# A change to a kernel

A Trainium2 kernel in raw Bass. Each change is traced through the code before it is run; then its result is given, and at the end why.

## The inputs

The reference program's inputs, by name, type and shape:

~~~text
x: float32 [4, 512, 288]
cond_1152: float32 [4, 288]
L0_cond_P: float32 [288, 64]
L0_cond_W: float32 [2016, 288]
L0_cond_b: float32 [2016]
L1_cond_W_qkv: float32 [288, 864]
L1_cond_b_qkv: float32 [864]
L1_cond_W_proj: float32 [288, 288]
L1_cond_b_proj: float32 [288]
L1_cond_W_fc1: float32 [288, 1152]
L1_cond_b_fc1: float32 [1152]
L1_cond_W_fc2: float32 [1152, 288]
L1_cond_b_fc2: float32 [288]
L1_cond_W_ada: float32 [288, 1728]
L1_cond_b_ada: float32 [1728]
L2_cond_w_qkv: float32 [288, 864]
L2_cond_b_qkv: float32 [864]
L2_cond_w_proj: float32 [288, 288]
L2_cond_b_proj: float32 [288]
L2_cond_qn_g: float32 [18]
L2_cond_qn_b: float32 [18]
L2_cond_kn_g: float32 [18]
L2_cond_kn_b: float32 [18]
L2_cond_w1: float32 [288, 1152]
L2_cond_b1: float32 [1152]
L2_cond_w2: float32 [1152, 288]
L2_cond_b2: float32 [288]
L2_cond_w_ada: float32 [288, 1728]
L2_cond_b_ada: float32 [1728]
L3_cond_w_adaln: float32 [288, 1728]
L3_cond_b_adaln: float32 [1728]
L3_cond_w_qkv: float32 [288, 864]
L3_cond_b_qkv: float32 [864]
L3_cond_w_proj: float32 [288, 288]
L3_cond_b_proj: float32 [288]
L3_cond_w_gate: float32 [288, 4]
L3_cond_w1: float32 [4, 288, 1152]
L3_cond_b1: float32 [4, 1152]
L3_cond_w2: float32 [4, 1152, 288]
L3_cond_b2: float32 [4, 288]
~~~

## The kernel

This version passes the check below. Parts that the changes do not touch are left out, as marked.

~~~python
from contextlib import ExitStack
import numpy as np
import concourse.bass as bass
from concourse import mybir
F32 = mybir.dt.float32
F32R = mybir.dt.float32r
ALU = mybir.AluOpType
ACT = mybir.ActivationFunctionType
AX = mybir.AxisListType.X
B, N, C = 4, 512, 288
H, HD = 16, 18
FF = 4 * C
D = 64
LAYERS = 3
EXPERTS = (1, 1, 4)
TT = N // 128
FT = FF // 128
# ... lines 18 to 30 left out
EBASE = [sum(EXPERTS[:l]) for l in range(LAYERS + 1)]
# ... lines 32 to 34 left out
def ticks():
    seq = [("p", 0, i, 0) for i in range(PTICKS)]
    starts_a, starts_m = [], []
    for l in range(LAYERS):
# ... lines 39 to 46 left out
for _l in range(LAYERS):
    PIECES += [("w1", _l, 0, c) for c in range(3)] + [("w2", _l, 0, c) for c in range(3)]
    if _l + 1 < LAYERS:
        PIECES += [("wq", _l + 1, 0, c) for c in range(3)]
for _e in range(1, EXPERTS[-1]):
    PIECES += [("w1", LAYERS - 1, _e, c) for c in range(3)] + [("w2", LAYERS - 1, _e, c) for c in range(3)]
# ... lines 53 to 56 left out
def attention_window(l, b):
    y, z, y2 = b + 1, b - 1, b + 2
    out = [(0, "agate", l, b, 0)]
# ... lines 60 to 65 left out
    proj = (6, 8, 10, 16) if l != 1 else (7, 13, 16, 19)
    if z >= 0:
        out += [(proj[t], "proj", l, z, t) for t in range(TT)]
    if y < B:
        out += [(t, "place", l, y, g) for g, t in enumerate((8, 16, 26 if l == 1 else 24, 32))]
        if l != 1:
            out += [(t, "qk", l, y, j) for j, t in enumerate((2, 4, 12, 19, 26))]
            out += [(t, "v", l, y, k) for k, t in enumerate((14, 21, 22, 24))]
        else:
            for k, t in enumerate((0, 2, 3, 5)):
                out += [(t, "tok", l, y, TT + k), (t + 2, "var", l, y, TT + k)]
            out += [(7, "root", l, y, 1), (9, "inverse", l, y, 1)]
            out += [(t, "qk", l, y, j) for j, t in enumerate((4, 6, 12, 23, 28))]
            out += [(t, "v", l, y, k) for k, t in enumerate((10, 11, 14, 15))]
    if y2 < B:
        out += [(4 + t, "stats1", l, y2, t) for t in range(TT)]
        out += [(12 if l == 1 else 20, "mean1", l, y2, 0)]
        out += [(t, "ln1", l, y2, c) for c, t in enumerate((18, 20, 21) if l == 1 else (27, 28, 30))]
        if l == 1:
            for k, t in enumerate((24, 26, 27, 29)):
                out += [(t, "tok", l, y2, k), (t + 2, "var", l, y2, k)]
            out += [(31, "root", l, y2, 0), (33, "inverse", l, y2, 0)]
    if b == 0:
        out += [(2, "wp", l, 0, 0)] if l > 0 else []
    if b == 1:
        out += [(2, "mlpc", l, 0, 0)]
    if b == B - 1:
        out += [(2 + t, "stats2", l, 0, t) for t in range(TT)] + [(12, "mean2", l, 0, 0)]
        out += [(t, "ln2", l, 0, c) for c, t in enumerate((19, 21, 23))]
        first = PIECE["w1", l, 0, 0]
        out += [(t, "load", l, first + q, 0) for q, t in enumerate((0, 0, 5, 9, 13, 17))]
        out += [(4 + 4 * q, "split", l, first + q, 0) for q in range(6)]
        if l + 1 < LAYERS:
            out += [(t, "load", l, PIECE["wq", l + 1, 0, 0] + q, 0) for q, t in enumerate((21, 26))]
        else:
            out += [(10, "wg", l, 0, 0)]
    return out
def leaving(l):
    out = [(2, "out", l, STEPS - 1, 0), (4, "turn", l, STEPS - 1, 0)]
    out += [(6 + 2 * t, "proj", l, B - 1, t) for t in range(TT)] + [(15, "b2", l, 0, 0)]
    out += [(t // 2, "stats2", l, 1, t) for t in range(TT)] + [(2, "mean2", l, 1, 0)]
    return out + [(t, "ln2", l, 1, c) for c, t in enumerate((9, 11, 13))]
def dense_window(l, v):
    n = l + 1
    out = [(4, "fin", l, v - 1, 0)] if v > 0 else []
    if v == 0:
        out += leaving(l)
        out += [(8, "load", l, PIECE["wq", n, 0, 2], 0)]
        for c in range(3):
            out += [(4 + 5 * c, "centre", n, c, 0)] if n == 1 else []
            out += [(5 + 5 * c, "split", n, PIECE["wq", n, 0, c], 0)]
        out += [(17, "bias", n, 0, 0)]
    if v == 1:
        out += [(0, "ones", n, 0, 0)]
        out += [(t // 2, "stats2", l, 2, t) for t in range(TT)] + [(2, "mean2", l, 2, 0)]
        out += [(t, "ln2", l, 2, c) for c, t in enumerate((7, 9, 11))]
        out += [(10 + t // 2, "stats1", n, 0, t) for t in range(TT)] + [(12, "mean1", n, 0, 0)]
        out += [(t, "ln1", n, 0, c) for c, t in enumerate((17, 19, 21))]
    if v == 2:
        out += [(0, "vones", n, 0, 0)]
        out += [(t // 2, "stats2", l, 3, t) for t in range(TT)] + [(3, "mean2", l, 3, 0)]
        if n != 1:
            out += [(t, "ln2", l, 3, c) for c, t in enumerate((8, 10, 12))]
            out += [(t, "qk", n, 0, j) for j, t in enumerate((5, 7, 9, 13, 15))]
            out += [(t, "place", n, 0, g) for g, t in enumerate((9, 11))]
            out += [(16, "v", n, 0, 0), (17, "v", n, 0, 1)]
            out += [(14 + w, "warm", n, w, 0) for w in range(4)]
        else:
            out += [(t, "ln2", l, 3, c) for c, t in enumerate((10, 12, 14))]
            for k, t in enumerate((5, 6, 7, 8, 9, 11, 13, 15)):
                out += [(t, "tok", n, 0, k), (t + 2, "var", n, 0, k)]
            out += [(10, "root", n, 0, 0), (12, "inverse", n, 0, 0), (17, "root", n, 0, 1), (19, "inverse", n, 0, 1)]
            out += [(16, "qk", n, 0, 0), (17, "qk", n, 0, 1)]
            out += [(t, "place", n, 0, g) for g, t in enumerate((20, 25))]
    if v == 3:
        if n != 1:
            out += [(0, "v", n, 0, 2), (1, "v", n, 0, 3)]
            out += [(w - 4, "warm", n, w, 0) for w in range(4, 16)]
            out += [(6, "max", n, 0, 0)]
            out += [(5 + t // 2, "stats1", n, 1, t) for t in range(TT)] + [(7, "mean1", n, 1, 0)]
            out += [(t, "ln1", n, 1, c) for c, t in enumerate((12, 14, 16))]
        else:
            out += [(t, "v", n, 0, t) for t in range(TT)]
            out += [(t, "qk", n, 0, j) for j, t in ((2, 5), (3, 7), (4, 8))]
            out += [(3 + w, "warm", n, w, 0) for w in range(16)]
            out += [(13, "max", n, 0, 0)]
            out += [(3 + t // 2, "stats1", n, 1, t) for t in range(TT)] + [(5, "mean1", n, 1, 0)]
            out += [(t, "ln1", n, 1, c) for c, t in enumerate((10, 11, 12))]
            for k, t in enumerate((15, 16, 17, 18)):
                out += [(t, "tok", n, 1, k), (t + 2, "var", n, 1, k)]
            out += [(20, "root", n, 1, 0), (22, "inverse", n, 1, 0)]
        out += [(21, "fin", l, 3, 0)]
        out += [(18, "place", n, 0, 2), (18, "place", n, 0, 3)]
    return out
def expert_window(l, v):
    e, b = divmod(v, B)
    out = [(4, "fin", l, v - 1, 0)] if v > 0 else []
    if v == 0:
        out += leaving(l)
    if e == 0:
        out += [(3, "gate", l, b, 0), (5, "gexp", l, b, 0), (7, "weigh", l, b, 0)]
        if 0 < b < B - 1:
            out += [(5 + t // 2, "stats2", l, b + 1, t) for t in range(TT)] + [(7, "mean2", l, b + 1, 0)]
            out += [(t, "ln2", l, b + 1, c) for c, t in enumerate((12, 14, 16))]
    if e + 1 < EXPERTS[l]:
        first = PIECE["w1", l, e + 1, 0]
        if b > 0:
            for q, t in enumerate((6, 12)):
                n = first + 2 * (b - 1) + q
                out += [(t - 6, "load", l, n, 0), (t, "split", l, n, 0)]
    if v == EXPERTS[l] * B - 1:
        out += [(21, "fin", l, v, 0)]
    return out
def opening():
    out = [(0, "ones", 0, 0, 0), (0, "vones", 0, 0, 0)]
    out += [(2 + g, "onerow", 0, 0, g) for g in range(4)]
    for b, (t, u) in enumerate(((0, 1), (2, 3), (6, 7), (9, 10))):
        out += [(t, "ym", 0, b, 0), (u, "l0", 0, b, 0)]
# ... lines 184 to 193 stand in the diff
    out += [(t, "warm", 0, w, 0) for w, t in enumerate((15, 15, 16, 17, 18, 19, 20, 21, 24, 25, 26, 27, 28, 29, 30, 31))]
    out += [(t, "ln1", 0, 1, c) for c, t in enumerate((26, 28, 30))]
    return out + [(23, "max", 0, 0, 0)]
def items():
    out = [(t, *key) for t, *key in opening()]
    for l in range(LAYERS):
        for b in range(B):
            out += [(AT[l] + 32 * b + t, *key) for t, *key in attention_window(l, b)]
        for v in range(B * EXPERTS[l]):
            rows = dense_window(l, v) if EXPERTS[l] == 1 else expert_window(l, v)
            out += [(MT[l] + 2 * FT * v + t, *key) for t, *key in rows]
    out += [(t + 3, "scale", l, b, 1 + (kind == "mean2")) for t, kind, l, b, k in out if kind in ("mean1", "mean2")]
    return sorted(out, key=lambda x: x[0])
ITEMS = items()
ON_BANK = ("ln1", "ln2", "qk", "tok", "v", "max", "proj", "gate")
def number(kinds):
    return {tuple(key): n for n, key in enumerate(key for t, *key in ITEMS if key[0] in kinds)}
MISC = number(ON_BANK)
HELD = number(("ln1", "ln2", "qk"))
HELD_KEYS = list(HELD)
NORM = number(("mean1", "mean2"))
NORM_KEYS = list(NORM)
QKS = number(("qk",))
# ... lines 217 to 224 stand in the diff
    if s >= 2:
        return 3 + (16 * (s - 2) + i) % 3
    if l == 0 and s == 0:
        return (5, 6, 0, 1, 2)[i % 5]
    return 5 + i % 2
def row_room(l, s, i):
    k = 16 * s + i
# ... lines 232 to 244 stand in the diff
    for t, *key in ITEMS:
        if key[0] in LAG[engine]:
            out[min(t + LAG[engine][key[0]], len(TICKS) - 1)].append(tuple(key))
    return out
def query_unit(i):
    return i // 8, 1 - i % 2, i % 8 // 2
def key_unit(u):
    return u % 4 // 2, u % 2, u // 4
def build(nc, a, out):
    with ExitStack() as ctx:
        start = nc.sbuf_base + (-nc.sbuf_base) % 32
        def at(offset, name, shape, dt=F32):
            return nc.alloc_sbuf_tensor_at(name, shape, dt, offset=start + offset)
        ps = ctx.enter_context(nc.psum_tensor("ps", [128, 8, 512], F32))
        sk_rows = nc.dram_tensor("sk_rows", (B, SKP), F32)
        gate_rows = nc.dram_tensor("gate_rows", (LAYERS, B, 2, C), F32).ap()
        heads_t = nc.dram_tensor("heads_t", (B, 2 * H, 2, HD, N), F32).ap()
        o_w1, o_w2, o_qk, o_stage, o_wq, o_v, o_hq, o_ot, o_pr, o_raw, o_wp, o_rest = (
            0, 23040, 43776, 76544, 84736, 102016, 112256, 122496, 134784, 151168, 161408, 166016)
        W1 = [at(o_w1, "W1a", [128, 5, FF], F32R), at(o_qk, "W1b", [128, 5, FF], F32R)]
        W2 = [at(o_w2, "W2a", [128, 2, FT, C], F32R), at(o_qk + 23040, "W2b", [128, 2, FT, C], F32R)]
        QK = at(o_qk, "QK", [128, 4, 2, 2, N], F32R)
        stage = at(o_stage, "stage", [126, 2, 2, N], F32R)
        WQ = at(o_wq, "WQ", [128, 5, 3 * C], F32R)
        V = at(o_v, "V", [128, 2, TT, 320])
        HQ = at(o_hq, "HQ", [128, 5, N], F32R)
        HQ0 = at(o_ot, "HQ0", [128, 5, N], F32R)
        oT = at(o_ot, "oT", [128, 5, N])
        oTok = at(o_ot + 10240, "oTok", [128, 16, 32])
        Pr = at(o_pr, "Pr", [128, 2, 4, N])
        G = at(o_pr, "G", [128, 3, 2, N], F32R)
        g32 = at(o_pr + 12288, "g32", [128, 2, N])
# ... lines 277 to 297 left out
        ada = rest("ada", [128, LAYERS, 3, 4, B])
# ... lines 299 to 308 left out
        agate = rest("agate", [128, 2, C])
# ... lines 310 to 340 left out
        arow = at(o_w1 + 20736, "arow", [B, 2, C])
# ... lines 342 to 379 left out
        ada_in = [sem(f"ada_in{l}") for l in range(LAYERS)]
# ... lines 381 to 493 left out
        def target(kind, l, i):
            return hq(i) if kind == "ln1" else hm(l, i)
        def hq_over(l, b):
            ends = [("v", l, b, TT - 1), ("tok", l, b, 2 * TT - 1) if l == 1 else ("qk", l, b, QT - 1)]
            return max(MISC[k] for k in ends) + 1
        def proj_over(l, b):
            return MISC["proj", l, b, TT - 1] + 1
# ... lines 501 to 517 left out
        def _(sp):
# ... lines 519 to 527 left out
            for l in range(LAYERS):
# ... lines 529 to 531 left out
                return src.broadcast_to([128, C])
            def load_piece(n):
                kind, l, e, c = PIECES[n]
                if n >= 2:
                    sp.wait_ge(raw_lo, n - 1)
                if kind == "w1" and l == 1 and c == 0:
                    sp.wait_ge(misc_full, MISC["qk", 1, B - 1, QT - 1] + 1)
                dst, landed = raw[:, n % 2, :], raw_in[n % 2]
                if kind == "w2":
                    k = 3 * c
                    sp.dma_start(dst[:, 0:3 * C].rearrange("p (t c) -> p t c", c=C),
                                 a[f"w2_{l}"][e, 128 * k:128 * (k + 3), :].rearrange("(t p) c -> p t c", p=128)).then_inc(landed, 16)
                    return
                src, cols = (a["w_qkv"][l], 3 * C) if kind == "wq" else (a[f"w1_{l}"][e], FF)
                if c < 2:
                    sp.dma_start(dst[:, 0:cols], src[128 * c:128 * c + 128, :]).then_inc(landed, 16)
                    return
                for r in range(3):
                    sp.dma_start(dst[32 * r:32 * r + 32, 0:cols], src[256:C, :]).then_inc(landed, 16)
                if kind == "wq":
                    sp.dma_start(dst[BROW:BROW + 2, 0:cols], a["b_qkv"][l:l + 1, :].broadcast_to([2, cols])).then_inc(landed, 16)
            load_piece(0)
            load_piece(1)
            sp.dma_start(WP[:, :, :], a["w_proj"][0]).then_inc(wp_in, 16)
            sp.dma_start(qkcol[:, :, :], a["qkcol"]).then_inc(col_in, 16)
            sp.wait_ge(skew_ev, 4)
            sp.dma_start(sk_rows.ap(), skrow[:, :]).then_inc(skew_out, 16)
            sp.wait_ge(skew_out, 16)
            sp.dma_start(Up[0:32, :, :], bass.AP(sk_rows, 0, [[62, 32], [SKP, B], [1, D]])).then_inc(skew_in, 16)
            sp.wait_ge(consts, 9)
            sp.dma_start(Up[32:64, :, 32:64], bass.AP(sk_rows, 64, [[62, 32], [SKP, B], [1, 32]])).then_inc(skew_in, 16)
            load_piece(2)
            def gate_row(l, v):
# ... lines 565 to 572 stand in the diff
                key = ("qk", l, b, j)
                sp.wait_ge(low_done, HELD[key] + 1)
                z, n = QKS[key] % 2, QROWS[j] // HD
                for part in range(2):
                    sp.dma_start(heads_t[b, 7 * j:7 * j + n, part],
                                 stage[0:QROWS[j], z, part, :].bitcast(F32)).then_inc(heads_out[j], 16)
            def place(l, b, g):
                for j in range(8 * g // 7, (8 * g + 7) // 7 + 1):
                    sp.wait_ge(heads_out[j], 32 * (B * l + b + 1))
                if b > 0:
                    sp.wait_ge(b_full, 16 * (STEPS * l + 4 * (b - 1) + g + 1))
                elif l > 0:
                    sp.wait_ge(b_full, 16 * STEPS * l)
                    if g >= 2:
                        sp.wait_ge(f_full, FT * B * EBASE[l])
                for qk in range(2):
                    for half in range(2):
                        h, r = 8 * g + 4 * qk + 2 * half, HALF * half
                        both, single = (0, QR2) if qk == 0 else (QR1, 0)
                        sp.dma_start(QK[r + both:r + both + 2 * HD, g, qk, :, :].bitcast(F32),
                                     heads_t[b, h:h + 2].rearrange("h p d n -> (p d) h n")).then_inc(qk_in[g], 16)
                        sp.dma_start(QK[r + single:r + single + HD, g, qk, :, :].bitcast(F32),
                                     heads_t[b, h:h + 2, 0].rearrange("h d n -> d h n")).then_inc(qk_in[g], 16)
                if b == 0 and l > 0:
                    one_rows(g)
            def one_rows(g):
                sp.wait_ge(ones_set, 1)
                for half in range(2):
                    row = HALF * half + QROW
                    sp.dma_start(QK[row:row + 1, g, 1, :, :].bitcast(F32),
                                 HQ[BROW:BROW + 1, 4, :].bitcast(F32).unsqueeze(1).broadcast_to([1, 2, N])).then_inc(qk_in[g], 16)
            def place_max(l, s):
# ... lines 605 to 610 left out
            def load_rows(kind, l, b):
                if kind == "wp":
                    sp.wait_ge(acc_free, TT * B * EBASE[l])
                    sp.dma_start(WP[:, :, :], a["w_proj"][l]).then_inc(wp_in, 16)
                elif kind == "agate":
                    n = B * l + b
                    if n == 0:
                        sp.wait_ge(l0_done, B * TT)
                    sp.wait_ge(gate_out, 16 * (2 * l + 1))
                    if n >= 2:
                        sp.wait_ge(misc_free, proj_over(*divmod(n - 2, B)))
                    sp.dma_start(agate[:, n % 2, :], wide(gate_rows[l, b, 0:1, :])).then_inc(agate_in[n % 2], 16)
                elif kind == "mlpc":
                    sp.wait_ge(gate_out, 16 * (2 * l + 2))
                    if l > 0:
                        sp.wait_ge(fin_done, B * l)
                    sp.dma_start(b1col[:, 0:EXPERTS[l], :], a[f"b1_{l}"]).then_inc(mlp_in, 16)
                    for b in range(B):
                        sp.dma_start(gbc[:, b, :], wide(gate_rows[l, b, 1:2, :])).then_inc(mlp_in, 16)
                    if EXPERTS[l] > 1:
                        sp.dma_start(rawg[:, 0:2, :], a["w_gate"][0:256, :].rearrange("(s p) n -> p s n", p=128)).then_inc(mlp_in, 16)
                        for r in range(3):
                            sp.dma_start(rawg[32 * r:32 * r + 32, 2, :], a["w_gate"][256:C, :]).then_inc(mlp_in, 16)
                else:
                    sp.wait_ge(misc_full, proj_over(l, B - 1))
                    for e in range(EXPERTS[l]):
                        sp.dma_start(b2row[:, e, :], wide(a[f"b2_{l}"][e:e + 1])).then_inc(b2_in, 16)
            for todo in agenda("SP"):
                for kind, l, i, k in todo:
                    if kind == "qk":
                        spill(l, i, k)
                    elif kind == "place":
                        place(l, i, k)
                    elif kind == "max":
                        place_max(l, i)
                    elif kind == "load":
# ... lines 647 to 655 stand in the diff
                sp.wait_ge(out_ready, TT * (b + 1))
                sp.dma_start(out[b].rearrange("(t p) c -> p t c", p=128), X[:, TT * b:TT * b + TT, :]).then_inc(out_done, 16)
            sp.wait_ge(out_done, 16 * B)
        @block.gpsimd
        def _(pool):
            pool.memset(ident[:, :], 0.0).then_inc(pool_done, 1)
            pool.memset(below[:, :], 0.0).then_inc(pool_done, 1)
            pool.memset(mask[:, :], 0.0).then_inc(pool_done, 1)
            pool_steps[0] = 3
            pool.wait_ge(pool_done, 3)
            pool.affine_select(out=ident[:, :], in_=ident[:, :], compare_op=ALU.not_equal, fill=1.0,
                               base=0, pattern=[[-1, 128]], channel_multiplier=1).then_inc(consts, 1)
            pool.affine_select(out=below[:, :], in_=below[:, :], compare_op=ALU.is_ge, fill=-1.0,
                               base=0, pattern=[[1, D]], channel_multiplier=-1).then_inc(consts, 1)
            pool.memset(neghalf[:, :], -0.5).then_inc(consts, 1)
            pool.memset(halves[:, 0:1], 0.5).then_inc(consts, 1)
            pool.memset(halves[:, 1:2], -0.5).then_inc(consts, 1)
            pool.affine_select(out=mask[:, :], in_=mask[:, :], compare_op=ALU.is_ge, fill=1.0,
                               base=0, pattern=[[-1, D]], channel_multiplier=1).then_inc(pool_done, 1)
            pool.wait_ge(pool_done, pool_step())
            pool.wait_ge(consts, 5)
            pool.tensor_copy(mask[32:64, 32:64], below[32:64, 32:64]).then_inc(consts, 1)
            pool.wait_ge(consts, 6)
            pool.memset(mask[32:64, 0:32], 0.0).then_inc(consts, 1)
            pool.wait_ge(consts, 7)
            pool.memset(Up[:, :, :], 0.0).then_inc(consts, 1)
            pool.wait_ge(consts, 8)
            pool.tensor_tensor(ident2[:, :], ident[0:D, 0:D], ident[0:D, 0:D], ALU.add).then_inc(consts, 1)
            pool.wait_ge(consts, 9)
            def add_unit(r):
                unit = (ident[0:D, 0:D] if r < DEGREE - 1 else ident2[:, :]).unsqueeze(1).broadcast_to([D, B, D])
                for x in range(2):
# ... lines 688 to 700 left out
            for j in range(D):
                root_pair(j)
                for slot, kind, *args in BACKGROUND:
                    if kind == "split" and slot == j:
# ... lines 705 to 726 left out
            def work(kind, l, i, k):
# ... lines 728 to 743 left out
                elif kind in ("ln1", "ln2", "qk"):
                    h = HELD[key]
                    pool.wait_ge(misc_free, MISC[key] + 1)
                    if kind == "qk":
# ... lines 748 to 760 left out
                elif kind == "proj":
# ... lines 762 to 765 left out
                elif kind == "tok":
# ... lines 767 to 773 left out
                elif kind == "root":
# ... lines 775 to 788 left out
                elif kind == "split":
                    low_weights(i)
                elif kind == "wg":
# ... lines 792 to 811 left out
        def _(dve):
# ... lines 813 to 909 left out
            def finish(l, v):
# ... lines 911 to 913 left out
                dve.wait_ge(fin_done, min(U, B * EBASE[LAYERS - 1])) if U > 0 else None
# ... lines 915 to 932 left out
            def choose(l, b):
                n = MISC["gate", l, b, 0]
# ... lines 935 to 983 left out
            def work(kind, l, i, k):
                key = (kind, l, i, k)
                if kind == "l0":
# ... lines 987 to 1033 left out
                elif kind == "proj":
# ... lines 1035 to 1040 left out
                    dve.tensor_tensor(ptmp[:, p % 2, :], ps[:, 7, 0:C], agate[:, n % 2, :], ALU.mult).then_inc(misc_free, 1)
                elif kind == "var":
                    n = TOK["tok", l, i, k]
# ... lines 1044 to 1048 left out
                elif kind == "root":
# ... lines 1050 to 1059 left out
                elif kind == "inverse":
                    n = ROOT["root", l, i, k]
# ... lines 1062 to 1072 left out
                elif kind == "warm":
# ... lines 1074 to 1077 left out
                elif kind == "gate":
# ... lines 1079 to 1098 left out
        def _(act):
            def high_weights(n):
# ... lines 1101 to 1109 left out
                elif kind != "wq" and e == 1:
                    act.wait_ge(b_full, 16 * STEPS * LAYERS)
# ... lines 1112 to 1120 left out
            act.activation(cexp[:, :, :], ccol[:, :, :], ACT.Exp, scale=-1.0).then_inc(silu_exp, 1)
            def gram_copy(j):
# ... lines 1123 to 1125 left out
                act.activation(RG[:, j % 2, j:D], ps[0:D, 2 + j % 2, j:D], ACT.Copy, scale=4.0).then_inc(g_copied, 1)
            def gram_scale(j):
# ... lines 1128 to 1131 left out
                act.activation(RG2[:, j % 2, j + 1:D], RG[:, j % 2, j + 1:D], ACT.Copy, scale=roots[:, j, 1:2]).then_inc(g_scaled, 1)
# ... lines 1133 to 1135 left out
            def skew_spread():
                act.wait_ge(skew_sum, 1)
                sc = 2.0 ** -SQUARINGS
                for i, x in enumerate((sc, -sc)):
                    act.activation(EX[:, 0, i], Up[:, :, :], ACT.Copy, scale=x / DEGREE).then_inc(exp_ev, 1)
                for i, x in enumerate((sc, -sc)):
                    act.activation(BB[:, i], Up[:, :, :], ACT.Copy, scale=x).then_inc(skew_done, 1)
# ... lines 1143 to 1152 left out
            def exp_copy(r):
                k = 1.0 / (DEGREE - 1 - r) if r < DEGREE - 1 else 1.0
                for x in range(2):
                    act.wait_ge(exp_mm, 2 * r + x + 1)
                    act.activation(EX[:, (r + 1) % 2, x].rearrange("p b j -> p (b j)"), ps[0:D, 6 + x, 0:B * D],
                                   ACT.Copy, scale=k).then_inc(exp_ev, 1)
            def row_copy(l, v, bank):
                n = AROW["arow", l, v, 0]
                act.wait_ge(arow_mm, n + 1)
                if n >= 2:
                    last = [key for key, m in AROW.items() if m == n - 2][0]
                    if last in AGATE:
                        act.wait_ge(gate_out, 16 * (AGATE.index(last) + 1))
                    else:
                        act.wait_ge(acol_mm, ACOL[last] + 1)
                act.activation(arow[:, n % 2, :], ps[0:B, bank, 0:C], ACT.Copy).then_inc(arow_ev, 1)
            def column_copy(l, v, bank):
                n = ACOL["arow", l, v, 0]
                act.wait_ge(acol_mm, n + 1)
                q = (0, 1, 3, 4).index(v)
                act.activation(ada[:, l, 0:2, q, :], ps[:, bank, C:C + 2 * B].rearrange("p (c b) -> p c b", b=B), ACT.Copy)
                act.activation(ada[0:96, l, 2, q, :], ps[0:96, bank, C + 2 * B:C + 3 * B], ACT.Copy).then_inc(acol_ev, 1)
            background = dict(x=xt_copy, y=y_copy, exp=exp_copy, skew=skew_copy, turn=lambda: skew_spread(),
                              high=high_weights, bias=bias_row, arow=row_copy, acol=column_copy)
# ... lines 1177 to 1195 left out
            def scale_rows(key):
# ... lines 1197 to 1201 left out
                for t in range(TT):
                    act.activation(xn[:, t, 0:C], X[:, TT * b + t, :], ACT.Identity, bias=shift[:, t:t + 1],
                                   scale=rstd[:, t:t + 1]).then_inc(xn_part, 1)
                act.wait_ge(xn_part, TT * (i + 1))
                act.activation(xn[:, :, C:C + 64].rearrange("p t (r c) -> p t r c", r=2),
                               xn[:, :, C - 32:C].unsqueeze(2).broadcast_to([128, TT, 2, 32]), ACT.Copy).then_inc(xn_ready, 1)
            def room(kind, l, b):
                if kind == "ln1":
                    if b == 0 and l > 0:
                        act.wait_ge(misc_full, proj_over(l - 1, B - 1))
                    elif b == 1 and l > 0:
                        act.wait_ge(f_full, FT * (B * EBASE[l - 1] + 3))
                    elif b > 1:
                        act.wait_ge(misc_full, hq_over(l, b - 1))
                elif b == 0:
                    act.wait_ge(misc_full, hq_over(l, B - 1))
                elif b == 1:
                    act.wait_ge(av_done, 4 * STEPS * (l + 1))
                elif EXPERTS[l] == 1:
                    if b == 2:
                        act.wait_ge(f_full, FT * (B * EBASE[l] + 1))
                    else:
                        act.wait_ge(b_full, 16 * STEPS * (l + 1))
                elif b == 2:
                    act.wait_ge(misc_full, proj_over(l, B - 1))
                else:
                    act.wait_ge(misc_full, hq_over(l, B - 1))
            def work(kind, l, i, k):
                key = (kind, l, i, k)
                if kind == "ym":
                    act.wait_ge(ym_mm, i + 1)
                    if i >= 2:
# ... lines 1234 to 1245 stand in the diff
                if kind == "bias":
                    bias_row(l)
                    return
                if kind == "scale":
                    scale_rows(("mean1" if k == 1 else "mean2", l, i, 0))
                    return
                if kind == "root":
                    act.wait_ge(var_set, ROOT[key] + 1)
                    act.activation(qroot[:, 1, :, :], qvar[:, ROOT[key] % 2, :, :], ACT.Sqrt).then_inc(root_set, 1)
                    return
                if kind == "wg":
                    act.wait_ge(mlp_in, mlp_in_total(l))
                    for c in range(2):
                        act.activation(Wg[:, c, :], rawg[:, c, :], ACT.Copy).then_inc(wg_hi, 1)
                    act.activation(Wg[0:96, 4, :], rawg[0:96, 2, :], ACT.Copy).then_inc(wg_hi, 1)
                    return
                if kind == "gexp":
                    act.wait_ge(logits, i + 1)
                    act.activation(tmp4[:, 1, :, :], tmp4[:, 0, :, :], ACT.Exp).then_inc(cw_exp, 1)
                    return
                bank = ps[:, 7, :]
                if kind == "max":
                    m = STEPS * l + i
                    act.wait_ge(misc_full, MISC[key] + 1)
                    if m >= 2:
                        act.wait_ge(mrow_in[m % 2], 64 * (m // 2))
                    act.activation(mrow[:, m % 2, :], bank[0:4], ACT.Copy).then_inc(misc_free, 1)
                elif kind == "tok":
                    if i == 0:
                        act.wait_ge(raw_lo, PIECE["wq", l, 0, 2] + 1)
                    else:
                        act.wait_ge(misc_full, MISC["qk", l, i - 1, 2 if k < TT else QT - 1] + 1)
                    act.wait_ge(misc_full, MISC[key] + 1)
                    act.activation(QN[:, k % TT, C * (k // TT):C * (k // TT) + C], bank[:, 0:C], ACT.Copy).then_inc(misc_free, 1)
                elif kind in ("ln1", "ln2"):
                    if k == 0:
                        room(kind, l, i)
                    rows, v = 128 if k < 2 else 96, 0 if kind == "ln1" else 2
                    shift, scale = ada[0:rows, l, k, v, i:i + 1], ada[0:rows, l, k, v + 1, i:i + 1]
                    dst = hold(key)
                    act.wait_ge(misc_full, MISC[key] + 1)
                    act.activation(dst[0:rows], bank[0:rows], ACT.Identity, bias=shift, scale=scale)
                    act.activation(parts(target(kind, l, i), k)[0], bank[0:rows], ACT.Identity,
                                   bias=shift, scale=scale).then_inc(misc_free, 1)
                else:
# ... lines 1291 to 1296 left out
                    if l == 1:
                        act.wait_ge(col_in, 16)
                        bias, scale = qkcol[0:rows, k, 1:2], qkcol[0:rows, k, 0:1]
                        act.activation(dst[0:rows], bank[0:rows], ACT.Identity, bias=bias, scale=scale)
                        act.activation(stage[0:rows, q % 2, 0, :], bank[0:rows], ACT.Identity,
                                       bias=bias, scale=scale).then_inc(misc_free, 1)
# ... lines 1303 to 1305 left out
            def exp_unit(l, s, u):
# ... lines 1307 to 1311 left out
                act.activation(Pr[:, t % 2, 2 * half + pair, :], ps[:, (16 * s + u) % 3, :], ACT.Exp, scale=SCALE).then_inc(b_free, 1)
            def gelu_tile(l, s):
# ... lines 1314 to 1321 left out
                act.activation(g32[:, n % 2, :], ps[:, 4, :], ACT.Gelu if l == 1 else ACT.Gelu_apprx_tanh,
                               bias=b1col[:, e, s % FT:s % FT + 1]).then_inc(f_free, 1)
# ... lines 1324 to 1333 left out
        def _(pe):
# ... lines 1335 to 1396 left out
            def row_product(l, v, bank):
                n = AROW["arow", l, v, 0]
                if v == 0:
                    pe.wait_ge(ada_in[l], 32)
                    pe.wait_ge(silu_done, 1)
                if n > 0:
                    pe.wait_ge(arow_ev, n)
                    pe.wait_ge(acol_ev, sum(m < n for key, m in AROW.items() if key in ACOL))
                if n == 0:
                    pe.wait_ge(y_ev, B)
                for c, rows in enumerate((128, 128, 34)):
                    ins = mm(ps[0:B, bank, 0:C], csil[0:rows, c, :], WA[l][0:rows, c, C * v:C * v + C], start=c == 0, stop=c == 2)
                ins.then_inc(arow_mm, 1)
            def turn_columns(l, v, bank):
                n = AROW["arow", l, v, 0]
                pe.wait_ge(arow_ev, n + 1)
                for c in range(3):
                    for r in range(1 if c < 2 else 3):
                        rows = 128 if c < 2 else 32
                        ins = mm(ps[32 * r:32 * r + rows, bank, C + B * c:C + B * c + B],
                                 arow[:, n % 2, 128 * c:128 * c + rows], ident[0:B, 0:B], start=True, stop=True)
                ins.then_inc(acol_mm, 1)
            background = dict(x=x_transpose, y=y_product, skew=skew_rows, turn=lambda: skew_transpose(), exp=exp_round,
                              arow=row_product, acol=turn_columns)
# ... lines 1421 to 1444 left out
            def query_scores(l, s, i):
# ... lines 1446 to 1461 left out
                if k == 33:
                    if l > 0:
                        pe.wait_ge(f_free, FT * B * EBASE[l])
                    else:
                        pe.wait_ge(acol_ev, len(ACOL))
                        pe.wait_ge(arow_ev, len(AROW))
# ... lines 1468 to 1500 left out
            def hidden(l, s):
                n = FT * B * EBASE[l] + s
                e, b, ft = s // (B * FT), s // FT % B, s % FT
                if ft == 0:
                    pe.wait_ge(low_done, HELD["ln2", l, b, 2] + 1)
# ... lines 1506 to 1518 left out
                if ft == 0:
                    pe.wait_ge(raw_lo, PIECE["w2", l, e, 2] + 1)
                    if s == 0:
                        pe.wait_ge(b_free, 16 * STEPS * (l + 1))
                for t in range(TT):
                    if ft == 0 and s > 0:
                        pe.wait_ge(acc_free, TT * (U - 1) + t + 1)
                    for p, (x, w) in enumerate(((0, 0), (1, 0), (0, 1))):
                        ins = mm(ps[:, t, 0:C], G[:, n % 3, x, 128 * t:128 * t + 128], W2[e % 2][:, w, ft, :],
                                 start=ft == 0 and p == 0, stop=ft == FT - 1 and p == 2)
                    if ft == FT - 1:
                        ins.then_inc(acc_full, 1)
                if ft < FT - 1:
                    ins.then_inc(g_used, 1)
            def work(kind, l, i, k):
                key = (kind, l, i, k)
                if kind == "warm":
                    for x in (2 * i, 2 * i + 1):
                        query_scores(l, x // 16, x % 16)
                    return
                if kind == "ym":
                    pe.wait_ge(mid_ev, 2)
                    pe.wait_ge(y_ev, i + 1)
                    if i > 0:
                        pe.wait_ge(ym_ev, i)
                    mm(ps[0:D, 0, :], Mid[:, i, :], YT[:, i, :], start=True, stop=True).then_inc(ym_mm, 1)
                    return
                if kind == "l0":
                    pe.wait_ge(ym_ev, i + 1)
                    for t in range(TT):
                        n = TT * i + t
                        if n >= 3:
                            pe.wait_ge(l0_done, n - 2)
# ... lines 1552 to 1563 stand in the diff
                bank = ps[:, 7, :]
                if kind in ("ln1", "ln2"):
                    pe.wait_ge(xn_ready, NORM["mean" + kind[-1], l, i, 0] + 1)
                    rows = 128 if k < 2 else 96
                    for t in range(TT):
                        ins = pe.transpose(bank[0:rows, 128 * t:128 * t + 128], xn[:, t, 128 * k:128 * k + rows], ident[:, :])
                elif kind == "qk" and l == 1:
                    pe.wait_ge(qn_ready, TT * (ROOT["root", l, i, 0 if k < 2 else 1] + 1))
                    for t in range(TT):
                        ins = pe.transpose(bank[0:QROWS[k], 128 * t:128 * t + 128], QN[:, t, 126 * k:126 * k + QROWS[k]], ident[:, :])
                elif kind in ("qk", "tok", "v"):
                    pe.wait_ge(low_done, HELD["ln1", l, i, 2] + 1)
                    pe.wait_ge(bias_set, l + 1)
                    pe.wait_ge(ones_set, l + 2)
                    x = hq(i)
                    if kind == "qk":
                        ins = seven(bank[0:QROWS[k]], lambda w, h, r: WQ[0:r, w, 126 * k:126 * k + QROWS[k]],
                                    lambda w, h, r: x[0:r, h, :], QROWK)
                    else:
                        t, c = (k % TT, C * (k // TT)) if kind == "tok" else (k, 2 * C)
                        ins = seven(bank[:, 0:C], lambda w, h, r: x[0:r, h, 128 * t:128 * t + 128],
                                    lambda w, h, r: WQ[0:r, w, c:c + C], QROWK)
                elif kind == "max":
                    pe.wait_ge(a_free, 16 * (STEPS * l + i + 1))
                    for t in range(TT):
                        ins = pe.transpose(bank[0:4, 128 * t:128 * t + 128], negmax[:, (STEPS * l + i) % 2, t, :], ident[:, :])
                elif kind == "proj":
                    pe.wait_ge(wp_in, 16 * (l + 1))
                    pe.wait_ge(ot_ready, STEPS * l + 4 * i + 4)
                    for g in range(4):
                        ins = mm(bank[:, 0:C], oT[:, (STEPS * l + 4 * i + g) % 5, 128 * k:128 * k + 128], WP[:, g, :],
                                 start=g == 0, stop=g == 3)
                else:
                    pe.wait_ge(low_done, HELD["ln2", l, i, 2] + 1)
                    pe.wait_ge(wg_lo, 3)
                    x = hm(l, i)
                    for t in range(TT):
                        ins = seven(bank[:, 4 * t:4 * t + 4], lambda w, h, r: x[0:r, h, 128 * t:128 * t + 128],
                                    lambda w, h, r: Wg[0:r, w, :], KROWS)
                ins.then_inc(misc_full, 1)
            todo = agenda("PE")
            for tick, (what, l, s, u) in enumerate(TICKS):
                tiles = EXPERTS[l] * B * FT
                if what == "m" and u == 0 and s < tiles:
                    hidden(l, s)
                if what == "m" and (u, s) == (1, 0):
                    values(l, STEPS - 1, TT - 1)
                for key in todo[tick]:
                    work(*key)
                if what == "m" and u == 1 and s >= 2:
                    back(l, s - 2)
                if what == "a":
                    for i in (2 * u, 2 * u + 1):
                        key_scores(l, s, i)
                    if s + 2 < STEPS:
                        for i in (2 * u, 2 * u + 1):
                            query_scores(l, s + 2, i)
                    if u == 0 and s > 0:
                        values(l, s - 1, TT - 1)
                    if u in (2, 4, 6):
                        values(l, s, (u - 2) // 2)
BACKGROUND = sorted(
    [(4 + 3 * n, "skew", n) for n in range(4)] + [(20, "turn")] + [(23 + 2 * r, "exp", r) for r in range(ROUNDS)] +
    [(t, "x", n // 3, n % 3) for n, t in enumerate((15, 16, 17, 19, 21, 22, 26, 28, 30, 34, 36, 38))] +
# ... lines 1628 to 1635 stand in the diff
    g = {k: np.asarray(v) for k, v in inputs.items()}
    L = (dict(ada="L1_cond_W_ada", ba="L1_cond_b_ada", wq="L1_cond_W_qkv", bq="L1_cond_b_qkv", wp="L1_cond_W_proj",
              bp="L1_cond_b_proj", w1="L1_cond_W_fc1", b1="L1_cond_b_fc1", w2="L1_cond_W_fc2", b2="L1_cond_b_fc2"),
         dict(ada="L2_cond_w_ada", ba="L2_cond_b_ada", wq="L2_cond_w_qkv", bq="L2_cond_b_qkv", wp="L2_cond_w_proj",
              bp="L2_cond_b_proj", w1="L2_cond_w1", b1="L2_cond_b1", w2="L2_cond_w2", b2="L2_cond_b2"),
         dict(ada="L3_cond_w_adaln", ba="L3_cond_b_adaln", wq="L3_cond_w_qkv", bq="L3_cond_b_qkv",
              wp="L3_cond_w_proj", bp="L3_cond_b_proj", w1="L3_cond_w1", b1="L3_cond_b1", w2="L3_cond_w2",
              b2="L3_cond_b2"))
    f32 = np.float32
    o = {"x": g["x"], "P": g["L0_cond_P"], "PT": g["L0_cond_P"].T}
    iu, ju = np.triu_indices(D, k=1)
    at = np.where(iu < 32, 62 * iu + ju, 62 * (ju - 31) + 2 + iu - 32)
    o["Wsk"] = np.zeros((C + 1, SKP), f32)
    o["Wsk"][:C, at] = g["L0_cond_W"].T
    o["Wsk"][C, at] = g["L0_cond_b"]
    o["cond"] = np.zeros((128, 3, B), f32)
    for c, rows in enumerate((128, 128, 32)):
        o["cond"][:rows, c, :] = g["cond_1152"].T[128 * c:128 * c + rows]
    heads = [(0, 4 * (j // 8) + j % 8) if j % 8 < 4 else (1, 4 * (j // 8) + j % 8 - 4) for j in range(2 * H)]
    order = np.array([C * qk + HD * h + d for qk, h in heads for d in range(HD)] + list(range(2 * C, 3 * C)))
    o["ada_w"] = np.zeros((LAYERS, C + 2, 6 * C), f32)
    o["w_qkv"] = np.zeros((LAYERS, C, 3 * C), f32)
    o["b_qkv"] = np.zeros((LAYERS, 3 * C), f32)
    o["w_proj"] = np.zeros((LAYERS, 128, 4, C), f32)
    o["qkcol"] = np.zeros((126, QT, 2), f32)
    for j, (qk, h) in enumerate(heads):
        rows = slice(HD * (j % 7), HD * (j % 7) + HD)
        o["qkcol"][rows, j // 7, 0] = g["L2_cond_kn_g" if qk else "L2_cond_qn_g"]
        o["qkcol"][rows, j // 7, 1] = g["L2_cond_kn_b" if qk else "L2_cond_qn_b"]
    for l in range(LAYERS):
        n = L[l]
        o["ada_w"][l, :C] = g[n["ada"]]
# ... lines 1668 to 1672 left out
        for h in range(H):
            o["w_proj"][l, 32 * (h % 4):32 * (h % 4) + HD, h // 4, :] = g[n["wp"]][HD * h:HD * h + HD]
# ... lines 1675 to 1679 left out
        o[f"b2_{l}"] = g[n["b2"]].reshape(E, C)
    o["w_gate"] = g["L3_cond_w_gate"]
    return {k: np.ascontiguousarray(v) for k, v in o.items()}
# ... lines 1683 to 1693 left out
~~~

## The check

Each version is built for the chip and then run in the instruction-level simulator with its race detector on. The run must end, and the outputs must be finite and agree with the reference within bounds. A version can fail by a data race, a semaphore race, a deadlock, NaN or inf, wrong values, a read of memory that it has not written, or a refusal by the build. The simulator fills memory that was never written with NaN and refuses most reads of bytes that still belong to an earlier tile. The race detector takes semaphore waits and drains, with what follows from them, as order. Queue order serves between TensorE's matmuls and transposes, except in the row-tile case below; on another engine it does not order a compute instruction's write after an earlier compute instruction's read, whatever the distance. It also counts as data races, when nothing orders them, two engines on one PSUM bank and 32-partition quadrant, reads included; two matmuls from different row tiles of one tiling mode into one bank and quadrant; and two Pool instructions in which different Q7 cores both read or both write the same 16 partitions, the cores being counted from each operand's start partition. A wait on an engine's compute instruction covers its earlier compute instructions. Most reads of SBUF or PSUM bytes last written under another tensor's name are refused, padding included.

## Change 1, to the kernel above

~~~diff
--- before.py
+++ after.py
@@ -184,10 +184,6 @@
     out += [(1, "stats1", 0, 0, t) for t in range(TT)] + [(1, "mean1", 0, 0, 0)]
     out += [(t, "ln1", 0, 0, c) for c, t in enumerate((5, 7, 9))]
     out += [(11, "stats1", 0, 1, t) for t in range(TT)] + [(12, "mean1", 0, 1, 0)]
-    rows = [(2, 1, 0), (3, 1, 1), (4, 1, 2), (6, 1, 3), (8, 1, 4), (10, 1, 5),
-            (12, 2, 0), (16, 2, 1), (18, 2, 2), (20, 2, 3), (22, 2, 4), (24, 2, 5)]
-    for t, l, v in rows:
-        out += [(t, "arow", l, v, 0)] + ([(t + 1, "acol", l, v, 0)] if v not in (2, 5) else [])
     out += [(t, "qk", 0, 0, j) for j, t in enumerate((11, 13, 17, 20, 23))]
     out += [(t, "v", 0, 0, k) for k, t in enumerate((14, 16, 19, 22))]
     out += [(15, "place", 0, 0, 0), (19, "place", 0, 0, 1), (22, "place", 0, 0, 2), (25, "place", 0, 0, 3)]
@@ -217,8 +213,7 @@
 QK_KEYS = list(QKS)
 TOK = number(("tok",))
 ROOT = number(("root",))
-AROW = {("arow", 0, v, 0): v for v in range(6)}
-AROW.update({key: 6 + n for key, n in number(("arow",)).items()})
+AROW = {("arow", l, v, 0): 6 * l + v for l in range(LAYERS) for v in range(6)}
 ACOL = {key: n for n, key in enumerate([key for key in AROW if key[2] not in (2, 5)])}
 AGATE = [key for key in AROW if key[2] in (2, 5)]
 def row_bank(l, s, i):
@@ -232,13 +227,13 @@
     before = [m for m in range(k) if row_bank(l, m // 16, m % 16) == row_bank(l, s, i)]
     return before[-1] + 1 if before else 0
 LAG = {
-    "PE": dict(ym=0, l0=0, arow=0, acol=0, ln1=0, ln2=0, qk=0, tok=0, v=0, max=0, proj=0, gate=0, warm=0),
-    "ACT": dict(ym=0, arow=0, acol=0, scale=0, root=1, ln1=0, ln2=0, qk=0, tok=0, max=0, split=0, bias=0, wg=0, gexp=0),
+    "PE": dict(ym=0, l0=0, ln1=0, ln2=0, qk=0, tok=0, v=0, max=0, proj=0, gate=0, warm=0),
+    "ACT": dict(ym=0, scale=0, root=1, ln1=0, ln2=0, qk=0, tok=0, max=0, split=0, bias=0, wg=0, gexp=0),
     "DVE": dict(l0=0, inverse=0, stats1=0, stats2=0, mean1=0, mean2=0, v=0, proj=0, out=0, turn=0, warm=0, var=0, root=0, centre=0, fin=0,
                 gate=0, weigh=0),
     "POOL": dict(mean1=1, mean2=1, ln1=1, ln2=1, qk=1, out=1, proj=1, tok=1, root=3, split=1, centre=1, fin=1, wg=1,
                  ones=0, vones=0),
-    "SP": dict(arow=0, onerow=0, qk=2, max=1, place=0, load=0, wp=0, agate=0, mlpc=0, b2=0),
+    "SP": dict(onerow=0, qk=2, max=1, place=0, load=0, wp=0, agate=0, mlpc=0, b2=0),
 }
 def agenda(engine):
     out = [[] for _ in TICKS]
@@ -565,8 +560,9 @@
                 key = ("arow", l, v, 0)
                 sp.wait_ge(arow_ev, AROW[key] + 1)
                 sp.dma_start(gate_rows[l, :, v // 3, :], arow[:, AROW[key] % 2, :]).then_inc(gate_out, 16)
-            gate_row(0, 2)
-            gate_row(0, 5)
+            for l in range(LAYERS):
+                gate_row(l, 2)
+                gate_row(l, 5)
             phase_end(sp)
             sp.wait_ge(phase_over, 5)
             def spill(l, b, j):
@@ -647,9 +643,6 @@
                         load_piece(i)
                     elif kind == "onerow":
                         one_rows(k)
-                    elif kind == "arow":
-                        if i in (2, 5):
-                            gate_row(l, i)
                     else:
                         load_rows(kind, l, i)
             for b in range(B):
@@ -1234,12 +1227,6 @@
                         act.wait_ge(l0_mm, TT * (i - 1))
                     act.activation(YM[:, i % 2, :], ps[0:D, 0, :], ACT.Copy).then_inc(ym_ev, 1)
                     return
-                if kind == "arow":
-                    row_copy(l, i, 4)
-                    return
-                if kind == "acol":
-                    column_copy(l, i, 4)
-                    return
                 if kind == "split":
                     high_weights(i)
                     return
@@ -1552,12 +1539,6 @@
                         mm(ps[:, 1 + n % 3, 0:C], YM[:, i % 2, 128 * t:128 * t + 128], PT[:, :],
                            start=True, stop=True).then_inc(l0_mm, 1)
                     return
-                if kind == "arow":
-                    row_product(l, i, 4)
-                    return
-                if kind == "acol":
-                    turn_columns(l, i, 4)
-                    return
                 n = MISC[key]
                 if n > 0:
                     pe.wait_ge(misc_free, n)
@@ -1628,8 +1609,8 @@
     [(t, "y", b) for b, t in enumerate((18, 24, 32, 40))] +
     [(t, "high", n) for n, t in enumerate((28, 32, 46))] + [(t, "split", n) for n, t in enumerate((29, 33, 47))] +
     [(50, "bias", 0)] +
-    [(t, "arow", 0, v, 5) for v, t in enumerate((42, 46, 50, 52, 56, 60))] +
-    [(t, "acol", 0, v, 5) for v, t in ((0, 44), (1, 48), (3, 54), (4, 58))], key=lambda x: x[0])
+    [(41 + (7 * (6 * l + v)) // 5, "arow", l, v, 5) for l in range(LAYERS) for v in range(6)] +
+    [(41 + (7 * (6 * l + v) + 3) // 5, "acol", l, v, 5) for l in range(LAYERS) for v in (0, 1, 3, 4)], key=lambda x: x[0])
 _INS = (["x", "P", "PT", "Wsk", "cond", "ada_w", "w_qkv", "b_qkv", "w_proj", "qkcol",
          "w_gate"] + [f"{n}_{l}" for l in range(LAYERS) for n in ("w1", "b1", "w2", "b2")])
 def layout(inputs):
~~~

### Trace

1. The hunks, in order.
 - `opening()`: drops the "arow"/"acol" items of layers 1 and 2 (ticks 2 to 25).
 - `AROW`: now numbered `6 * l + v`. `ACOL` and `AGATE` derive from it.
 - `LAG`: "arow"/"acol" leave PE, ACT and SP.
 - SP prologue: `gate_row(l, 2)` and `gate_row(l, 5)` for all three layers before `phase_end(sp)`. Touches `arow`, `gate_rows`, `arow_ev`, `gate_out`.
 - SP agenda loop: "arow" branch removed.
 - ACT `work`: the `row_copy(l, i, 4)` and `column_copy(l, i, 4)` branches are removed.
 - PE `work`: the `row_product(l, i, 4)` and `turn_columns(l, i, 4)` branches are removed.
 - `BACKGROUND`: 18 "arow" entries and 12 "acol" entries, all on bank 5, with computed slots. Touches `arow_mm`, `arow_ev`, `acol_mm`, `acol_ev`, `arow`, `ada`.

2. Numbers. The old rows were in tick order (1,0) to (1,5), then (2,0) to (2,5), so they received 6 to 17. The new formula gives l=1, v=0 → 6 and l=2, v=5 → 17. `ACOL` has 12 entries in the same order, and `AGATE` is (0,2), (0,5), (1,2), (1,5), (2,2), (2,5). No count changes, so `wait_ge(acol_ev, len(ACOL))` at k == 33 still means 12 and `wait_ge(arow_ev, len(AROW))` still means 18.

3. Removed branches. Do any items of kind "arow" or "acol" remain in ITEMS to fall through to `MISC[key]`? The only printed producer was the removed loop, and `LAG` selects by kind, so such a key enters no agenda. This closes for the printed lines.

4. SP gate rows. The order is (0,2), (0,5), (1,2), (1,5), (2,2), (2,5), equal to `AGATE`. The `arow` slot is `AROW % 2`: 2→0, 5→1, 8→0, 11→1, 14→0, 17→1. `row_copy` for n = 4 has n-2 = 2, key (0,2) in AGATE at index 0, so it waits `gate_out` 16. For n = 7 the key is (0,5), so it waits 32. For n = 10 it waits 48. Could `gate_out` 32 be met by a mix of completions? The Trainium skill (DMA: Bandwidth & Descriptors) warns that two DMAs in flight on one semaphore fill each other's count. All six sum to 96. At 32, DMA 3 may add only after `arow_ev` 9, and n = 8 is copied after n = 7, which itself waits for 32. So the first two must be complete. That wait closes.

5. SP now waits `arow_ev` up to 18 before `phase_end(sp)`. Do the rows all come from the background phase? That depends on the slots, which are computed next.

6. Slots. "arow" n is at `41 + (7 * n) // 5`; "acol" n is at `41 + (7 * n + 3) // 5`, for v in 0, 1, 3, 4.
 - n=0: arow 41, acol 41+3//5 = 41.
 - n=1: arow 41+7//5 = 42, acol 41+10//5 = 43.
 - n=2: arow 41+14//5 = 43.
 - n=3: arow 45, acol 41+24//5 = 45.
 - n=4: arow 46, acol 41+31//5 = 47.
 - n=5: arow 48.
 - n=6: arow 49, acol 41+45//5 = 50. n=7: arow 50, acol 51.
 - n=16: arow 63, acol 41+115//5 = 64. n=17: arow 41+119//5 = 64.

7. Is acol always ahead of the next arow? At slot 43 both `(43, "arow", 0, 2, 5)` and `(43, "acol", 0, 1, 5)` stand. The list is built as all "arow" entries `+` all "acol" entries, then sorted with `key=lambda x: x[0]`. That sort compares only the slot and is stable, so the arow stays first. The tie at slot 41 is harmless, because arow 0 before acol 0 is the wanted order. The tie at 43 puts arow 2 before acol 1.

8. What PE does at arow (0,2). In `row_product(0, 2, 5)`, n = 2. It waits `arow_ev` 2. Row copies 0 and 1 give that, since neither has n >= 2 and each waits only for its `arow_mm`. Next comes `pe.wait_ge(acol_ev, sum(m < n for key, m in AROW.items() if key in ACOL))`. The members of ACOL below 2 are (0,0) and (0,1), so the value is 2.

9. Who raises `acol_ev` to 2? Its increment is the last line of `column_copy`: `.then_inc(acol_ev, 1)`. Column copy (0,0) gives 1. The second comes from column copy (0,1), which starts with `act.wait_ge(acol_mm, n + 1)` with `ACOL` n = 1, so it needs `acol_mm` 2. That is incremented by `ins.then_inc(acol_mm, 1)` in `turn_columns(0, 1, 5)` on PE. This entry stands behind arow (0,2) in the list, so PE reaches it only after the wait of step 8.

10. Could the runner separate the kinds? The PE and ACT loops over BACKGROUND are left out. The printed Pool loop walks BACKGROUND in list order within slot j, and PE's `background` dict maps each kind to a function for one such walk. With that order the PE stream holds the wait for `acol_ev` 2 ahead of the matmuls that lead to it. TensorE's reordering does not help: the Trainium skill (TensorE: Matmul & The Clock Gate) says only LDWEIGHTS is pulled ahead, while MATMULs stay in program order.

11. ACT on the same tie: row copy (0,2) comes first and waits `arow_mm` 3, which PE's blocked row product would give. Column copy (0,1) stands behind it. So ACT is stuck too, and SP stays at `gate_row(0, 2)` waiting `arow_ev` 3.

12. Did the old list have this tie? Old slots: arow 42, 46, 50, 52, 56, 60; acol 44, 48, 54, 58. acol (0,1) at 48 precedes arow (0,2) at 50, and no arow shares a slot with an acol. The wait was satisfiable there, and the fault is new.

13. Remaining harmful ties: n = 6 with acol 50 and arow 7 at 50 repeats the pattern, as does n = 16 with acol and arow 17 at 64. Slot 64 also lies beyond `range(D)` = 0..63 as printed for Pool. Whether PE and ACT have a tail for it is left out, and the verdict does not need it.

14. Weighing. The numbering, gate-row reuse and final counts close. The circular wait at slot 43 is reached on every schedule: PE needs `acol_ev` 2, ACT needs `acol_mm` 2, and PE issues that only later. It comes before any layer work could show wrong values. The one unseen part is the dispatch loop on PE and ACT. The forecast is a deadlock in the opening phase.

Verdict before the run: it deadlocks (chance of passing: 6 in 100).

### Result

The version deadlocked.

~~~text
DeadlockException: Deadlock detected!
simulate(): machine quiescent with 42 timeline(s) still parked — deadlock:
  core 0 I-13454: parked on SemWait { wait: SyncWait { sync_type: semaphore, id: 146, ant_name: Some("acol_ev"), wait_mode: sem_ge_imm, wait_value: Some(2), wait_reg: None }, receive_overhead_ns: 29 }
  core 0 I-1593: parked on SemWait { wait: SyncWait { sync_type: semaphore, id: 115, ant_name: Some("g_copied"), wait_mode: sem_ge_imm, wait_value: Some(45), wait_reg: None }, receive_overhead_ns: 35 }
  core 0 I-173: parked on SemWait { wait: SyncWait { sync_type: semaphore, id: 144, ant_name: Some("arow_ev"), wait_mode: sem_ge_imm, wait_value: Some(3), wait_reg: None }, receive_overhead_ns: 0 }
[cut]
~~~

## Trying a fix

Step 9 found it: the message's `acol_ev` 2 is PE's wait for arow (0,2), and `arow_ev` 3 is SP's `gate_row(0, 2)`; `g_copied` 45 is likely a knock-on. Step 13's ties at 50 and 64 are mended too, slot 64 included; the message is cut.

~~~diff
--- before.py
+++ after.py
@@ -1610,6 +1610,6 @@
     [(t, "high", n) for n, t in enumerate((28, 32, 46))] + [(t, "split", n) for n, t in enumerate((29, 33, 47))] +
     [(50, "bias", 0)] +
-    [(41 + (7 * (6 * l + v)) // 5, "arow", l, v, 5) for l in range(LAYERS) for v in range(6)] +
-    [(41 + (7 * (6 * l + v) + 3) // 5, "acol", l, v, 5) for l in range(LAYERS) for v in (0, 1, 3, 4)], key=lambda x: x[0])
+    [(41 + 6 * l + v, "arow", l, v, 5) for l in range(LAYERS) for v in range(6)] +
+    [(41 + 6 * l + v, "acol", l, v, 5) for l in range(LAYERS) for v in (0, 1, 3, 4)], key=lambda x: x[0])
 _INS = (["x", "P", "PT", "Wsk", "cond", "ada_w", "w_qkv", "b_qkv", "w_proj", "qkcol",
          "w_gate"] + [f"{n}_{l}" for l in range(LAYERS) for n in ("w1", "b1", "w2", "b2")])
~~~

Row n takes slot 41 + n, and its acol shares that slot. The stable sort puts arow n first, acol n second, and arow n+1 in the next slot. The last slot is 58, below the old 60. The failed run passed the same pairing at slot 41. All 18 rows and 12 columns remain. The risk is a hidden fault in the omitted PE or ACT loop, or in the layer 1 and 2 weight loads; a pass is likely. Chance of passing: 85 in 100.

The patched version passed the check.

The run confirms that the new order removes the cycle; the patched version was not run on a chip. The patch cures the fault: every "acol" now comes before the next "arow". All 18 rows and 12 columns stay in the background phase, in slots 41 to 58 instead of 41 to 64, so only the wider spread is given up.

## Why change 1 failed

The deciding rule comes from the code: a wait must not precede, on its own queue, work without which its count cannot be reached. A stable sort on the slot alone does not know that rule. Before the change the table kept it for layer 0, with each "acol" at a slot below the next "arow". For layers 1 and 2, `opening()` had an "acol" and the next "arow" together at ticks 3 and 4, and kept the rule because the loop appended that "acol" first. A chip would hang too, since the Trainium skill's page on debugging hangs names unsatisfiable semaphore waits as a cause; neither version was run there.

The trace in hindsight. The trace reached the real cause. Step 1 miscounts one range: the dropped items run from tick 2 to 24, not 25, since the last row, `(24, 2, 5)`, has no "acol"; the verdict does not rest on it. Steps 7 to 9 decided it, and the slots in steps 6 and 13 recount correctly: 43, 50 and 64 are all the harmful ties.

Steps 10 and 14 rested on the left-out PE and ACT dispatch loops; both runs agree with the assumed list order. Step 13 left open whether slot 64 is served. The patched version ends at 58, so its pass does not settle that point.

To carry over. When a hand-written schedule is replaced by slot formulas over two concatenated lists, check that the sorted order keeps each producer ahead of the wait that needs it on the same queue, and list every equal slot, where the stable sort leaves the order to the concatenation.
